# A change to a kernel

A Trainium2 kernel in raw Bass. Each change is traced through the code before it is run; then its result is given, and at the end why.

## The inputs

From the reference program:

~~~python
kernel_name = 'mk_recurrent_d2_jaxref_r8_8e7c6c'
~~~

The reference program's inputs, by name, type and shape:

~~~text
L0_attn_x: float32 [1, 2048, 128]
L0_attn_Wq: float32 [128, 128]
L0_attn_bq: float32 [128]
L0_attn_Wk: float32 [128, 128]
L0_attn_bk: float32 [128]
L0_attn_Wv: float32 [128, 128]
L0_attn_bv: float32 [128]
L0_ffn_Wqkv: float32 [384, 128]
L0_ffn_bqkv: float32 [384]
L0_ffn_Wo: float32 [128, 128]
L0_ffn_bo: float32 [128]
L0_ffn_g1: float32 [128]
L0_ffn_be1: float32 [128]
L0_ffn_g2: float32 [128]
L0_ffn_be2: float32 [128]
L0_ffn_Wg: float32 [8, 128]
L0_ffn_W1: float32 [8, 128, 512]
L0_ffn_b1: float32 [8, 512]
L0_ffn_W2: float32 [8, 512, 128]
L0_ffn_b2: float32 [8, 128]
L1_attn_W_qkv: float32 [128, 384]
L1_attn_W_out: float32 [128, 128]
L1_ffn_g1: float32 [128]
L1_ffn_g2: float32 [128]
L1_ffn_Wq: float32 [128, 128]
L1_ffn_Wkc: float32 [32, 128]
L1_ffn_Wvc: float32 [32, 128]
L1_ffn_Wo: float32 [128, 128]
L1_ffn_Wr: float32 [8, 128]
L1_ffn_expert_bias: float32 [8]
L1_ffn_sW1: float32 [128, 128]
L1_ffn_sW2: float32 [128, 128]
L1_ffn_sW3: float32 [128, 128]
L1_ffn_eW1: float32 [8, 128, 128]
L1_ffn_eW2: float32 [8, 128, 128]
L1_ffn_eW3: float32 [8, 128, 128]
~~~

## The kernel

This version passes the check below. Parts that the changes do not touch are left out, as marked.

~~~python
import math
from contextlib import ExitStack
import concourse.bass as bass
from concourse import mybir
P = 128
T = 2048
NT = T // P
D = 128
F32 = mybir.dt.float32
F32R = mybir.dt.float32r
BF16 = mybir.dt.bfloat16
I32 = mybir.dt.int32
# ... lines 13 to 16 left out
E0 = 8
# ... lines 18 to 20 left out
WINDOWS = -(-(NT + E0 - 1) // GROUP) * GROUP
# ... lines 22 to 33 left out
HM = 4
DM = D // HM
SCM = float(DM) ** -0.5
# ... lines 37 to 71 left out
EARLY = 9
TG = 4
NG = NT // TG
class Region:
    def __init__(self, tensor, size):
        self.tensor, self.size, self.at = tensor, size, 0
    def reset(self, at=0):
        self.at = at
# ... lines 80 to 92 left out
        self.engine, self.sem, self.n = engine, sem, 0
# ... lines 94 to 104 left out
    one = a[:, bass.ds(i, 1)]
# ... lines 106 to 124 left out
    at, found = 0, []
# ... lines 126 to 129 left out
def bass_recurrent_two_layers(nc, A, out):
    with ExitStack() as ctx:
        def sb(name, shape, dt=F32):
            return ctx.enter_context(nc.sbuf_tensor(name, shape, dt))
        def sem(name):
            return ctx.enter_context(nc.semaphore(name))
        ps = ctx.enter_context(nc.psum_tensor("ps", [P, 8, 512], F32))
        slots_in = nc.dram_tensor("slots_in", [WINDOWS * P, D], F32, kind="Internal").ap()
        slots_out = nc.dram_tensor("slots_out", [WINDOWS * P, D], F32, kind="Internal").ap()
        chunk_sums = nc.dram_tensor("chunk_sums", [NC, 2 * D], F32, kind="Internal").ap()
        region = Region(sb("region", [P, REGION]), REGION)
        x = sb("x", [P, NT, D])
        xn = sb("xn", [P, NT, D])
        xnT = sb("xnT", [P, T])
        qT = region.take(T)
        kT = region.take(T)
        v = region.take(NT, D)
        vfT = region.take(T)
# ... lines 148 to 154 stand in the diff
        b1_col = sb("b1_col", [P, E0, FC0])
        w1 = region.take(E0, F0)
        w2 = region.take(E0, FC0, D)
        b2_row = region.take(E0, D)
        ident = sb("ident", [P, P])
        ones = sb("ones", [P, P])
        before = sb("before", [P, P])
# ... lines 162 to 174 left out
        lg = sb("lg", [P, NT, E0])
# ... lines 176 to 184 left out
        base = sb("base", [P, E0])
        slot_f = sb("slot_f", [P, NT])
        slot = sb("slot", [P, NT], U32)
# ... lines 188 to 198 left out
        bq_col = sb("bq_col", [P, 1])
# ... lines 200 to 208 left out
        yT = xn[:, :, :].rearrange("p t d -> p (t d)")
# ... lines 210 to 219 left out
        each_group = [slice(TG * g, TG * (g + 1)) for g in range(NG)]
# ... lines 221 to 279 left out
        s_x = [sem(f"s_x{g}") for g in range(NG)]
        s_w0 = sem("s_w0"); s_rows0 = sem("s_rows0"); s_wexp = sem("s_wexp")
        s_const = sem("s_const"); s_zero = sem("s_zero"); s_zeroed = sem("s_zeroed")
        dve_step = sem("dve_step"); pool_step = sem("pool_step"); act_step = sem("act_step")
        var_ready = [sem(f"var{n}_ready") for n in range(5)]
        rstd_ready = [sem(f"rstd{n}_ready") for n in range(5)]
# ... lines 286 to 292 stand in the diff
        xg_loaded = sem("xg_loaded"); xg_turned = sem("xg_turned"); xgT_ready = sem("xgT_ready")
        h_done = sem("h_done"); even_ready = sem("even_ready"); odd_ready = sem("odd_ready"); w1s_ready = sem("w1s_ready")
        o_done = sem("o_done"); og_ready = sem("og_ready"); og_stored = sem("og_stored")
        gathered = [sem(f"gathered{g}") for g in range(NG)]
# ... lines 297 to 318 left out
        def window_experts(engine, i):
            _, e = nc.values_load_multi_w_load_instructions(
                wexp[0:1, bass.ds(i * GROUP, GROUP)], engines=(engine,), min_val=0, max_val=E0 - 1,
                skip_runtime_bounds_check_because="wexp is a count of experts, and taken to at most E0 - 1")
# ... lines 323 to 327 left out
        probs_before = lambda i: i + max(0, i - small)
        prob_flat = prob.rearrange("p a b -> p (a b)")
        prob_of = lambda i: prob_flat[:, i % 4 * (T // 2):][:, 0:(i + 1) * P] if i < small else prob[:, i % 2, 0:(i + 1) * P]
# ... lines 331 to 343 stand in the diff
                 EARLY + 4: [("scaled", 2), ("scaled", 3), ("inputs", 2), ("inputs", 3), ("gate", 0), ("gate", 1), ("gate", 2), ("gate", 3)],
                 EARLY + 5: [("whole", 0), ("whole", 1), ("whole", 2), ("whole", 3), ("gated", 0), ("gated", 1), ("gated", 2)],
                 EARLY + 6: [("gated", 3), ("xn1", 0), ("xn1", 1), ("xn1", 2), ("xn1", 3)]}
        late_order = [("scores", EARLY), ("scores", EARLY + 1)]
        for i in range(EARLY, NT):
            late_order.append(("values", i))
            if i + 2 < NT:
# ... lines 351 to 357 stand in the diff
        A_FILLS = dict(zip(("proj", "turn"), (a for a, _ in cuts([16, sum(i // 4 + 1 for i in range(NT))]))))
        beside = {0: [("turn1", 1)], 1: [("k1", 1), ("q1", 1), ("expand", 1)], 2: [("v1", 1), ("turn1", 2)],
# ... lines 360 to 388 left out
        drains = dict(turn1=1, k1=1, q1=1, v1=2, qkv=1, kaT=1, cum=1, cross=1, query=1)
# ... lines 390 to 400 left out
        def _(sp):
            for g, r in enumerate(each_group):
                sp.dma_start(x[:, r, :], A["x"].rearrange("(t p) d -> p t d", p=P)[:, r, :]).then_inc(s_x[g], 16)
            sp.dma_start(w0[:, :], A["w0"]).then_inc(s_w0, 16)
            sp.dma_start(cols0[:, :], A["cols0"]).then_inc(s_w0, 16)
            sp.dma_start(wgT[:, :], A["wgT"]).then_inc(s_w0, 16)
            sp.dma_start(rows0[:, :], A["rows0"].partition_broadcast(P)).then_inc(s_rows0, 16)
            sp.wait_ge(s_zero, 1)
            sp.dma_start(slots_in.rearrange("(w p) d -> p w d", p=P),
                         zeros[:, :].unsqueeze(1).broadcast_to([P, WINDOWS, D])).then_inc(s_zeroed, 16)
# ... lines 411 to 419 left out
            sp.wait_ge(scattered, 16 * NT)
# ... lines 421 to 423 left out
            with sp.Fori(1, GROUPS) as i:
                sp.wait_ge(xg_turned, i)
                sp.dma_start(xg[:, :, :], rin[:, bass.ds(i * GROUP, GROUP), :]).then_inc(xg_loaded, 16)
                sp.wait_ge(og_ready, i * GROUP)
                sp.dma_start(rout[:, bass.ds((i - 1) * GROUP, GROUP), :], og[:, :, :]).then_inc(og_stored, 16)
# ... lines 429 to 442 left out
        def _(pool):
# ... lines 444 to 463 left out
            def inverse_deviation(n, g, eps):
                r = each_group[g]
                pool.wait_ge(var_ready[n], TG * (g + 1))
                link(pool.tensor_scalar(vare[:, r], mv[:, r, 1], eps, None, ALU.add))
                if n < 1:
                    pool.tensor_tensor(rstd[:, r], vare[:, r], mhalf[:, r], ALU.pow).then_inc(rstd_ready[n], 1)
                else:
                    link(pool.tensor_tensor(rstd[:, r], vare[:, r], mhalf[:, r], ALU.pow))
                    link(pool.tensor_tensor(shift[:, r], mv[:, r, 0], rstd[:, r], ALU.mult))
                    pool.tensor_scalar(shift[:, r], shift[:, r], -1.0, None, ALU.mult).then_inc(rstd_ready[n], 1)
            def inverse_root(n, g, eps):
                r = each_group[g]
                pool.wait_ge(var_ready[n], TG * (g + 1))
                link(pool.tensor_tensor(msq[:, r], mv[:, r, 0], mv[:, r, 0], ALU.mult))
                link(pool.tensor_tensor(msq[:, r], msq[:, r], mv[:, r, 1], ALU.add))
                link(pool.tensor_scalar(vare[:, r], msq[:, r], eps, None, ALU.add))
                pool.tensor_tensor(rstd[:, r], vare[:, r], mhalf[:, r], ALU.pow).then_inc(rstd_ready[n], 1)
            for g in range(NG):
                inverse_deviation(0, g, 1e-5)
# ... lines 483 to 493 stand in the diff
            link(pool.memset(pair_ones[:, :], 0.0))
            for h in range(2):
# ... lines 496 to 498 left out
            link.mark(pool.tensor_copy(ident_b[:, :], ident[:, :]))
# ... lines 500 to 511 left out
                                        base=0, pattern=[[-D1, HG]], channel_multiplier=1))
                link(pool.affine_select(out=m_, in_=m_, compare_op=ALU.is_ge, fill=0.0,
                                             base=D1 - 1, pattern=[[D1, HG]], channel_multiplier=-1))
# ... lines 515 to 526 stand in the diff
                    pool.indirect_dma_start(out=moe[:, t, :], out_offset=None, in_=slots_out[:, :],
                                            in_offset=bass.IndirectOffsetOnAxis(ap=slot[:, t:t + 1], axis=0)).then_inc(gathered[g], 16)
            for g in range(NG):
                gather(g)
            pool.wait_ge(s_w1, 80)
            pool.tensor_scalar(wmq, wmq, rg1_col, None, ALU.mult).then_inc(wmq_ready, 1)
            pool.memset(vz[:, :, :, :], 0.0).then_inc(zeros_ready, 1)
            for n in (2, 3):
                for g in range(NG):
                    inverse_deviation(n, g, 1e-5)
            pool.wait_ge(rstd_ready[3], NG)
# ... lines 538 to 541 left out
            pool.wait_ge(x1_ready, NG)
# ... lines 543 to 557 left out
            def cross_product(g):
# ... lines 559 to 561 left out
                pool.tensor_tensor(qk[:, g % 2, :].rearrange("p (c s) -> p c s", s=CS),
                                   q1T[:, tokens(g)].rearrange("p (c s) -> p c s", s=CS),
                                   cums[:, 0, GC * g:GC * (g + 1)].unsqueeze(2).broadcast_to([P, GC, CS]), ALU.mult).then_inc(qk_ready, 1)
# ... lines 565 to 567 left out
            def cross_added(g):
                pool.wait_ge(cv_ready, 2 * g + 2)
                pool.wait_ge(n_ready, 2 * g + 2)
                pool.tensor_tensor(o1T[:, tokens(g)], o1T[:, tokens(g)], crossT[:, tokens(g)], ALU.add).then_inc(o1_ready, 1)
            def cross_weighted(g):
# ... lines 573 to 575 left out
                pool.tensor_tensor(c_, c_, v_, ALU.mult).then_inc(cv_ready, 1)
                pool.wait_ge(cv_ready, 2 * g + 1)
                pool.tensor_tensor(c_, c_, v_, ALU.add).then_inc(cv_ready, 1)
            steps = dict(expand=expand_keys, split=split_keys, product=cross_product, weighted=cross_weighted, added1=cross_added)
# ... lines 580 to 597 left out
            def low_rows(g):
                pool.wait_ge(xh_ready, g + 1)
                pool.tensor_tensor(xl[g], xnT[:, tokens(g)], xh[g].bitcast(F32), ALU.subtract).then_inc(xl_ready, 1)
# ... lines 601 to 625 left out
            def finish(n, some):
                pool.wait_ge(g1_ready, n + 1)
                pool.tensor_tensor(y[:, some, :], y[:, some, :], s0[:, some, :], ALU.mult).then_inc(prod_ready, 1)
                pool.wait_ge(prod_ready, n + 1)
                pool.tensor_tensor(y[:, some, :], y[:, some, :], x[:, some, :], ALU.add).then_inc(fin_ready, 1)
# ... lines 631 to 636 left out
        def _(dve):
# ... lines 638 to 644 left out
            def normalise(n, g, src, dst, ready=None):
                dve.wait_ge(var_ready[n], TG * (g + 1))
                dve.wait_ge(rstd_ready[n], g + 1)
                for t in range(TG * g, TG * (g + 1)):
                    ins = dve.tensor_scalar(dst[:, t, :], src[:, t, :], mv[:, t, 0:1], rstd[:, t:t + 1],
                                            ALU.subtract, ALU.mult)
                    if ready is None:
                        link.mark(ins)
                    else:
# ... lines 654 to 670 stand in the diff
                dve.wait_ge(d_filled, k + 1)
                dve.wait_ge(y0_ready, g + 1)
                dve.tensor_tensor(y[:, each_group[g], :], bank(k % 2).rearrange("p (t d) -> p t d", t=TG),
                                  y[:, each_group[g], :], ALU.add).then_inc(d_drained, 1)
                dve.wait_ge(d_drained, k + 1)
                variances(1, g, y)
            def norm(g):
                r = each_group[g]
                dve.wait_ge(yn_ready, TG * (g + 1))
# ... lines 680 to 689 stand in the diff
                link(dve.tensor_tensor(lg[:, :, :], lg[:, :, :], down_e[:, :, :], ALU.mult))
                link(dve.tensor_reduce(best[:, :], lg[:, :, :], AX.X, ALU.max))
                dve.tensor_tensor(onehot[:, :, :].rearrange("p e t -> p t e"), down_e[:, :, :],
                                  best[:, :].unsqueeze(2).broadcast_to([P, NT, E0]), ALU.is_equal).then_inc(onehot_ready, 1)
            def places(_):
                k = attention_fill["ranks", 0]
                dve.wait_ge(d_filled, k + 1)
                in_tile = bank(k % 2)[:, 0:NT * E0].rearrange("p (e t) -> p e t", e=E0)
                of_tile = bank(k % 2)[:, NT * E0:2 * NT * E0].rearrange("p (e t) -> p e t", e=E0)
# ... lines 699 to 702 left out
                dve.sem_inc(d_drained, 1)
# ... lines 704 to 712 left out
                dve.tensor_copy(slot[:, :], slot_f[:, :]).then_inc(slot_ready, 1)
                link(dve.tensor_tensor(wcmp[:, :, :], end[:, :].unsqueeze(1).broadcast_to([P, WINDOWS, E0]), wstart[:, :, :], ALU.is_le))
                link(dve.tensor_reduce(wexp_f[:, :], wcmp[:, :, :], AX.X, ALU.add))
                dve.tensor_scalar(wexp[:, :], wexp_f[:, :], float(E0 - 1), None, ALU.min).then_inc(wexp_ready, 1)
            def row_max(i):
# ... lines 718 to 730 left out
            def attention_out(i):
                k = attention_fill["values", i]
                dve.wait_ge(prob_ready, probs_before(i + 1))
                if i >= small:
                    link(dve.tensor_tensor(rsum[:, i, 0:1], rsum[:, i, 0:1], rsum[:, i, 1:2], ALU.add))
                link(dve.reciprocal(rinv[:, i:i + 1], rsum[:, i, 0:1]))
# ... lines 737 to 744 stand in the diff
            dve.wait_ge(s_wexp, 64)
            dve.wait_ge(wexp_ready, 1)
            def rows_turned(i):
                dve.wait_ge(xg_turned, i + 1)
                if not isinstance(i, int) or i > 0:
                    dve.wait_ge(h_done, i * GROUP)
                dve.tensor_copy(xgT[:, :, :], bank(0).rearrange("p (b d) -> p b d", b=GROUP)).then_inc(xgT_ready, 1)
            def mix(i, first=False, more=True):
# ... lines 753 to 763 left out
                for b in range(GROUP):
                    if b % 2 == 0:
                        dve.wait_ge(o_done, i * 2 + b // 2 + 1)
                    dve.tensor_tensor(og[:, b, :], bank(1 + 5 * (b // 2))[:, b * D:(b + 1) * D], b2_row[:, e[b], :], ALU.add).then_inc(og_ready, 1)
# ... lines 768 to 777 left out
            def gate_inputs(g):
# ... lines 779 to 781 left out
                dve.tensor_tensor(moe[:, r, :], moe[:, r, :], rows(be2_row, TG), ALU.add).then_inc(z_ready, 1)
# ... lines 783 to 787 left out
            def gated(g):
                r = each_group[g]
                dve.wait_ge(d_drained, attention_fill["values", TG * g + TG - 1] + 1)
                link(dve.scalar_tensor_tensor(out=moe[:, r, :], in0=moe[:, r, :], scalar=0.5, in1=s0[:, r, :],
                                              op0=ALU.mult, op1=ALU.mult))
                dve.tensor_tensor(x[:, r, :], x[:, r, :], moe[:, r, :], ALU.add).then_inc(x1_ready, 1)
                dve.wait_ge(x1_ready, g + 1)
                variances(3, g, x)
            steps = dict(scores=row_max, values=attention_out, added=experts_added, inputs=gate_inputs, whole=gate_whole, gated=gated)
# ... lines 797 to 799 left out
            def drain1(stage, g, dst, src):
                dve.wait_ge(f_filled, fill_of[stage, g] + 1)
                return dve.tensor_copy(dst, src)
            def turned1(g):
                drain1("turn1", g, xnT[:, tokens(g)], bank(1)).then_inc(f_drained, 1)
# ... lines 805 to 877 left out
            def shared_divided(i):
                dve.wait_ge(om_read, OSTEPS * i + 2)
                dst = at(om, i).rearrange("p (h d) -> p h d", h=HM)
# ... lines 881 to 887 left out
            steps = dict(turn1=turned1, q1=queries1, v1=values1, split=high_keys, kaT=keys_turned, xsum=chunk_sums, cum=cumulated,
# ... lines 889 to 984 left out
            def expert_rows(j, e):
# ... lines 986 to 990 left out
                dve.tensor_tensor(h1T[:, n_ % 2, :], sg[:, n_ % 2, :], bank(2 * (n_ % 2) + 1), ALU.mult).then_inc(h1T_ready, 1)
            def add_expert(j, e):
# ... lines 993 to 995 left out
                for t in range(q_):
# ... lines 997 to 1000 left out
                    dve.scalar_tensor_tensor(out=a_, in0=bank(4 + n_ % 2)[:, t * P:(t + 1) * P], scalar=c_, in1=a_,
                                             op0=ALU.mult, op1=ALU.add).then_inc(e_read, 1)
            def finish(some):
                dve.wait_ge(g1_ready, NCH + 1)
                link(dve.tensor_tensor(y[:, some, :], y[:, some, :], s0[:, some, :], ALU.mult))
                dve.tensor_tensor(y[:, some, :], y[:, some, :], x[:, some, :], ALU.add).then_inc(last_ready, 1)
# ... lines 1007 to 1059 left out
                    if j == 3 and e == 1:
                        combined(each_group[3])
            finish(halves[1])
# ... lines 1063 to 1097 stand in the diff
                    act.wait_ge(nmax_ready, i + 1)
                    if i >= small:
                        act.wait_ge(d_filled, attention_fill["values", i - 2] + 1)
                    elif i >= 4:
                        act.wait_ge(d_filled, attention_fill["values", i - 4] + 1)
                act.activation(prob_of(i)[:, a:b], scores_of(i)[:, a:b], ACT.Exp, bias=nmax[:, i:i + 1],
                               accum_out=rsum[:, i, piece:piece + 1]).then_inc(prob_ready, 1)
            pieces_of = lambda i: [(i, piece) for piece in range(2 if i >= small else 1)]
            turn = [A_FILLS["turn"]]
            def turned(i, blocks):
                for b in blocks:
                    k = turn[0]
                    n = min(4, i + 1 - b) * P
                    act.wait_ge(a_filled, k + 1)
                    act.activation(probT[:, k % 2, 0:n], bank(2 + k % 2)[:, 0:n], ACT.Copy).then_inc(a_drained, 1)
                    turn[0] += 1
            waiting = []
            def score(i):
                waiting.extend(pieces_of(i))
                if i < 2 or i == EARLY:
                    while waiting:
                        exponents(*waiting.pop(0))
            def value(i):
                blocks = range(0, i + 1, 4)
                turned(i, blocks[:2])
                if waiting:
                    exponents(*waiting.pop(0))
                turned(i, blocks[2:3])
# ... lines 1126 to 1132 stand in the diff
            def odd_windows(i, first=False):
                e = window_experts(mybir.EngineType.Activation, i)
                if not first:
                    act.wait_ge(o_done, i * 2)
                for b in (1, 3):
                    act.wait_ge(h_done, i * GROUP + b + 1)
                    for c in range(FC0):
                        ins = act.activation(hT[:, b, c * P:(c + 1) * P], bank(2 + b)[:, c * P:(c + 1) * P], ACT.Relu,
                                             bias=b1_col[:, e[b], c:c + 1])
                    ins.then_inc(odd_ready, 1)
            def weights_copied(i):
                e = window_experts(mybir.EngineType.Activation, i)
                for b in range(GROUP):
                    act.activation(w1s[:, b, :], w1[:, e[b], :], ACT.Copy).then_inc(w1s_ready, 1)
# ... lines 1147 to 1154 left out
            def gate(g):
                r = each_group[g]
                act.wait_ge(z_ready, g + 1)
                act.activation(gt[:, r, :], moe[:, r, :], ACT.Tanh, scale=0.5).then_inc(g_ready, 1)
            steps = dict(scores=score, values=value, gate=gate,
# ... lines 1160 to 1164 left out
            def keys1(g):
                if g == 0:
                    act.wait_ge(mask_ready, 1)
                    act.wait_ge(k0_filled, 1)
                    for h in range(HG):
                        ins = act.activation(k4[:, 0, :, h, :], bank(2).rearrange("p (c s) -> p c s", s=CS), ACT.Copy,
                                             scale=mask4[:, h:h + 1])
# ... lines 1172 to 1176 left out
                act.activation(kraw[:, :], bank(1), ACT.Copy).then_inc(f_drained, 1)
            def values1(g):
# ... lines 1179 to 1183 left out
                act.activation(vz[0:CS, g % 2, :, :].rearrange("p n (x h d) -> p n x h d", x=3, h=2)[:, :, 0:3:2, 0, :],
                               bank(1)[0:CS, :].rearrange("p (n e d) -> p n e d", e=2, d=D1), ACT.Copy).then_inc(f_drained, 1)
            def projected1(u):
# ... lines 1187 to 1189 left out
                for n in range(2):
                    ins = act.activation(qkv[:, 2 * u + n, :], bank(1)[:, W3 * n:W3 * (n + 1)], ACT.Copy,
                                         scale=rstdq[:, 2 * u + n:2 * u + n + 1])
                ins.then_inc(f_drained, 1)
            def expert_halves(e):
                act.activation(eh[e], e13[:, e, :], ACT.Copy).then_inc(eh_ready, 1)
            def cross(g):
                act.wait_ge(f_filled, fill_of["cross", g] + 1)
                act.activation(crossT[:, tokens(g)], bank(1), ACT.Tanh, scale=0.5 * SC1).then_inc(f_drained, 1)
            def chunk_exponents(i):
                act.wait_ge(s_read, i + 1)
                act.activation(sm[:, i % 2, :, :], sm[:, i % 2, :, :], ACT.Exp, scale=SC1).then_inc(p_ready, 1)
            def chunk_turned(i):
# ... lines 1203 to 1205 left out
                act.activation(p1T[:, :, :], ps[:, 2:4, :].rearrange("p b (n c) -> p (b n) c", c=P), ACT.Copy).then_inc(pT_ready, 1)
                if i + 1 < NT:
                    chunk_exponents(i + 1)
            def queries(i, parity, first=False):
# ... lines 1210 to 1212 left out
                act.activation(qm[0:R_ROWS, parity, :], bank(7)[0:R_ROWS, :], ACT.Copy).then_inc(qm_ready, 1)
            def maxima(i, parity):
                act.wait_ge(m_turned, i + 1)
                act.activation(qr[0:M_ROWS, parity, :], bank(7)[0:M_ROWS, :], ACT.Copy).then_inc(mr_ready, 1)
            def probabilities(i, t, first):
# ... lines 1218 to 1226 left out
                act.activation(pm[:, t // 2, t % 2 * HM * P:(t % 2 + 1) * HM * P], bank(SCORE_BANKS[n % 3]), ACT.Exp,
                               scale=SCM).then_inc(p_whole, 1)
# ... lines 1229 to 1233 left out
            def query_tile(i, parity, first=False):
# ... lines 1235 to 1238 left out
                act.activation(qtile2[:, parity, :, DM:2 * DM].bitcast(F32R), q, ACT.Copy).then_inc(tile_ready, 1)
            def first_queries(i):
                act.wait_ge(f_filled, fill_of["query", i] + 1)
                act.activation(qm[0:R_ROWS, i, :], bank(1)[0:R_ROWS, :], ACT.Copy).then_inc(f_drained, 1)
            act.wait_ge(s_w1, 80)
            steps = dict(k1=keys1, v1=values1, qkv=projected1, cross=cross, query=first_queries,
# ... lines 1245 to 1252 left out
            def rows1_projected(g):
                act.wait_ge(s1_filled, g + 1)
                act.activation(s0[:, each_group[g], :].rearrange("p t d -> p (t d)"), bank(7), ACT.Copy).then_inc(s1_ready, 1)
            def outputs_turned(g):
                act.wait_ge(omT_filled, g + 1)
                act.activation(xnT[:, tokens(g)], bank(7), ACT.Copy).then_inc(omT_ready, 1)
            def scaled_rows(g, some):
                act.wait_ge(rstd_ready[4], g + 1)
                act.wait_ge(omT_ready, g + 1)
                for t in some:
                    act.activation(om[:, TG * g + t, :], xn[:, TG * g + t, :], ACT.Copy,
                                   scale=rstd[:, TG * g + t:TG * g + t + 1]).then_inc(nx_ready, 1)
            def rows_turned1(g):
                act.wait_ge(nxT_filled, g + 1)
                act.activation(xnT[:, tokens(g)], bank(7), ACT.Copy, scale=rg2_col).then_inc(nxT_ready, 1)
            def high_rows(g):
                act.wait_ge(nxT_ready, g + 1)
                act.activation(xh[g], xnT[:, tokens(g)], ACT.Copy).then_inc(xh_ready, 1)
            drained = dict(s1=rows1_projected, omT=outputs_turned, nxT=rows_turned1)
# ... lines 1272 to 1303 left out
            def finish(tiles):
                act.wait_ge(e_read, added_by(tiles.stop))
                act.activation(y[:, tiles, :], xn[:, tiles, :], ACT.Silu).then_inc(g1_ready, 1)
# ... lines 1307 to 1328 left out
        def _(pe):
            def d_fill(k):
                if k >= 2:
                    pe.wait_ge(d_drained, k - 1)
                return bank(k % 2)
            def a_fill(k):
                if k >= 2:
# ... lines 1336 to 1364 stand in the diff
                for t in range(4 * g, 4 * g + 4):
                    ins = pe.matmul(o[:, P * (t % 4):P * (t % 4 + 1)], vfT[:, P * t:P * (t + 1)], W["o"], start=True, stop=True)
# ... lines 1367 to 1382 stand in the diff
                oh = onehot[:, :, :].rearrange("p e t -> p (e t)")
                pe.matmul(o[:, 0:NT * E0], before[:, :], oh, start=True, stop=True)
                pe.matmul(o[:, NT * E0:2 * NT * E0], ones[:, :], oh, start=True, stop=True).then_inc(d_filled, 1)
            turns = [A_FILLS["turn"]]
            def scores(i):
                n = (i + 1) * P
                if i == 0:
                    pe.wait_ge(a_drained, A_FILLS["turn"])
# ... lines 1391 to 1400 left out
            def turn_probs(i, b):
# ... lines 1402 to 1407 left out
                ins.then_inc(a_filled, 1)
                turns[0] += 1
                return k
            def weigh(i, b, k, o):
                pe.wait_ge(a_drained, k + 1)
# ... lines 1413 to 1415 left out
                if b + 4 > i:
                    ins.then_inc(d_filled, 1)
            def values(i):
                o = d_fill(attention_fill["values", i])
                last = None
                for b in range(0, i + 1, 4):
                    k = turn_probs(i, b)
                    if last is not None:
# ... lines 1424 to 1430 stand in the diff
            pe.wait_ge(wexp_ready, 1)
            pe.wait_ge(s_wexp, 64)
            pe.wait_ge(d_drained, attention_fill["values", EARLY - 1] + 1)
            pe.wait_ge(prob_ready, probs_before(EARLY))
# ... lines 1435 to 1480 left out
            pe.wait_ge(d_drained, D_FILLS["attention"] + len(attention_fill))
            pe.wait_ge(a_drained, A_FILLS["turn"] + sum(i // 4 + 1 for i in range(NT)))
# ... lines 1483 to 1487 left out
            def turn_next(g):
                o = fill("turn1", g)
                for t in range(TG):
                    pe.wait_ge(xn_ready, NT + TG * g + t + 1)
                    ins = pe.transpose(o[:, P * t:P * (t + 1)], xn[:, TG * g + t, :], ident[:, :])
                ins.then_inc(f_filled, 1)
            def keys1(g):
                if g == 0:
                    pe.wait_ge(f_drained, drained_by["turn1", 0])
                    pe.matmul(bank(2), wk1, xnT[:, tokens(0)], start=True, stop=True).then_inc(k0_filled, 1)
                    return
                pe.matmul(fill("k1", g), wk1, xnT[:, tokens(g)], start=True, stop=True).then_inc(f_filled, 1)
            def queries1(g):
                pe.matmul(fill("q1", g), wq1, xnT[:, tokens(g)], start=True, stop=True).then_inc(f_filled, 1)
# ... lines 1502 to 1664 left out
            steps = dict(turn1=turn_next, k1=keys1, q1=queries1, v1=values1, qkv=project1, kaT=turn_keys, cum=cumulate, cross=cross,
# ... lines 1666 to 1673 left out
            def project_rows(g):
                pe.wait_ge(o1_ready, g + 1)
                o = seven(s1_ready, g + 1)
                for t in range(TG):
                    ins = pe.matmul(o[:, P * t:P * (t + 1)], o1T[:, P * (TG * g + t):P * (TG * g + t + 1)], wout1, start=True, stop=True)
                ins.then_inc(s1_filled, 1)
# ... lines 1680 to 1741 left out
            def project(j, e):
                n_ = j * ES + e
                pe.wait_ge(h1T_ready, n_ + 1)
                if n_ >= 2:
                    pe.wait_ge(e_read, (n_ - 1) * (CH // P))
                for t in range(CH // P):
                    ins = pe.matmul(bank(4 + n_ % 2)[:, t * P:(t + 1) * P], h1T[:, n_ % 2, t * P:(t + 1) * P], e2[:, e, :],
                                    start=True, stop=True)
                ins.then_inc(e_filled, 1)
            pe.wait_ge(el_ready, ES)
            for j in range(NCH):
                for e in range(ES + 1):
# ... lines 1754 to 1760 left out
                    if e >= 1:
                        project(j, e - 1)
def layouts(np, i):
    c = np.ascontiguousarray
    a = {k: np.asarray(v) for k, v in i.items()}
    D_ = a["L0_attn_Wq"].shape[0]
# ... lines 1767 to 1773 stand in the diff
        b1=c(a["L0_ffn_b1"].reshape(8, 4, 128).transpose(2, 0, 1)),
        w2=c(a["L0_ffn_W2"].reshape(8, 4, 128, D_).transpose(2, 0, 1, 3)),
        b2=c(a["L0_ffn_b2"].reshape(-1)),
        wl1=c(np.concatenate([a["L1_attn_W_qkv"], a["L1_attn_W_out"], a["L1_ffn_Wq"].T, a["L1_ffn_Wkc"].T, a["L1_ffn_Wvc"].T,
                              a["L1_ffn_Wo"].T, a["L1_ffn_Wr"].T], axis=1)),
        g1c=c(np.stack([a["L1_ffn_g1"], a["L1_ffn_g2"]], axis=1)),
        rows1=c(a["L1_ffn_expert_bias"]),
        e13=c(np.concatenate([np.concatenate([a["L1_ffn_sW1"][None], a["L1_ffn_eW1"]]),
                              np.concatenate([a["L1_ffn_sW3"][None], a["L1_ffn_eW3"]])], axis=1).transpose(2, 0, 1)),
        e2=c(np.concatenate([a["L1_ffn_sW2"][None], a["L1_ffn_eW2"]]).transpose(2, 0, 1)),
    )
def kernel(**inputs):
# ... lines 1786 to 1789 left out
    shape = tuple(inputs["L0_attn_x"].shape)
# ... lines 1791 to 1796 left out
~~~

## The check

Each version is built for the chip and then run in the instruction-level simulator with its race detector on. The run must end, and the outputs must be finite and agree with the reference within bounds. A version can fail by a data race, a semaphore race, a deadlock, NaN or inf, wrong values, a read of memory that it has not written, or a refusal by the build. The simulator fills memory that was never written with NaN and refuses most reads of bytes that still belong to an earlier tile.

## Change 1, to the kernel above

~~~diff
--- before.py
+++ after.py
@@ -148,7 +148,7 @@
         y = sb("y", [P, NT, D])
         s0 = sb("s0", [P, NT, D])
         w0 = sb("w0", [P, 5 * D])
-        cols0 = sb("cols0", [P, 3])
+        cols0 = sb("cols0", [P, 5])
         rows0 = sb("rows0", [P, 6 * D])
         bv_row, bo_row, g1_row, be1_row, g2_row, be2_row = (rows0[:, n * D:(n + 1) * D] for n in range(6))
         wgT = sb("wgT", [P, E0])
@@ -286,7 +286,7 @@
         xn_ready = sem("xn_ready"); bq_ready = sem("bq_ready")
         d_filled = sem("d_filled"); d_drained = sem("d_drained")
         a_filled = sem("a_filled"); a_drained = sem("a_drained")
-        y0_ready = sem("y0_ready"); yn_ready = sem("yn_ready")
+        logits_filled = sem("logits_filled"); y0_ready = sem("y0_ready"); yn_ready = sem("yn_ready")
         y_ready = sem("y_ready"); onehot_ready = sem("onehot_ready")
         slot_ready = sem("slot_ready"); scattered = sem("scattered"); wexp_ready = sem("wexp_ready")
         score_done = sem("score_done"); nmax_ready = sem("nmax_ready"); prob_ready = sem("prob_ready")
@@ -331,13 +331,18 @@
         def bank(n):
             return ps[:, n, :]
         small = NT // 2
-        early_order = [("mha", 0), ("mha", 1), ("mha", 2), ("norm", 0), ("mha", 3), ("project", 0), ("norm", 1), ("norm", 2), ("norm", 3)]
-        early_order += [("turn_y", g) for g in range(NG)]
-        early_order += [("scores", 0), ("scores", 1), ("logits", 0), ("values", 0), ("scores", 2), ("values", 1), ("ranks", 0)]
-        for i in range(2, EARLY):
-            if i + 1 < EARLY:
-                early_order.append(("scores", i + 1))
+        early_order = [("mha", g) for g in range(NG)]
+        early_order += [("yn", 0), ("k", 0), ("k", 1), ("turn_y", 0), ("norm", 0), ("yn", 1), ("k", 2), ("k", 3), ("turn_y", 1), ("norm", 1),
+                        ("logits", 0), ("yn", 2), ("q", 0), ("q", 1), ("turn_y", 2), ("norm", 2), ("logits", 1), ("yn", 3), ("q", 2),
+                        ("turn_y", 3), ("logits", 2), ("logits", 3), ("q", 3)]
+        early_order += [("v", g) for g in range(NG)]
+        early_order += [("router", 0), ("norm", 3), ("scores", 0), ("scores", 1)]
+        for i in range(EARLY):
+            if i + 2 < EARLY:
+                early_order.append(("scores", i + 2))
             early_order.append(("values", i))
+            if i == 0:
+                early_order.append(("ranks", 0))
         after = {EARLY + 1: [("added", 0), ("added", 1)],
                  EARLY + 2: [("added", 2), ("added", 3)],
                  EARLY + 3: [("scaled", 0), ("scaled", 1), ("inputs", 0), ("inputs", 1)],
@@ -351,7 +356,7 @@
                 late_order.append(("scores", i + 2))
             late_order += after.get(i, [])
         attention_fill = {stage: NG + n for n, stage in enumerate(
-            b for b in early_order + late_order if b[0] in ("values", "mha", "turn_y", "logits", "ranks"))}
+            b for b in early_order + late_order if b[0] in ("values", "mha", "turn_y", "ranks"))}
         D_FILLS = dict(zip(
             ("xnT", "attention"),
             (a for a, _ in cuts([4, len(attention_fill)]))))
@@ -483,11 +488,23 @@
             pool.wait_ge(s_w0, 48)
             pool.tensor_scalar(bq_col[:, :], cols0[:, 2:3], float(D) ** -0.5, None, ALU.mult).then_inc(bq_ready, 1)
             pool.wait_ge(s_rows0, 16)
-            for g, r in enumerate(each_group):
-                pool.wait_ge(xn_ready, TG * (g + 1))
+            def rows_and_bias(g):
+                r = each_group[g]
                 pool.tensor_tensor(y[:, r, :], xn[:, r, :], rows(bo_row, TG), ALU.add).then_inc(y0_ready, 1)
-            for g in range(NG):
+            pool.wait_ge(xn_ready, NT)
+            rows_and_bias(0)
+            rows_and_bias(1)
+            rows_and_bias(2)
+            inverse_deviation(1, 0, 1e-5)
+            rows_and_bias(3)
+            for g in range(1, NG):
                 inverse_deviation(1, g, 1e-5)
+            pool.wait_ge(slot_ready, 1)
+            pool.wait_ge(y_ready, NT)
+            pool.wait_ge(s_zeroed, 16)
+            for t in range(NT):
+                pool.indirect_dma_start(out=slots_in[:, :], out_offset=bass.IndirectOffsetOnAxis(ap=slot[:, t:t + 1], axis=0),
+                                        in_=y[:, t, :], in_offset=None).then_inc(scattered, 16)
             link.mark(pool.memset(amask[:, :], 0.0))
             link.mark(pool.memset(mask4[:, :], 1.0))
             link.mark(pool.memset(head_blocks[:, :], 1.0))
@@ -515,12 +532,6 @@
             link.mark(pool.tensor_copy(amask_b[:, :], amask[:, :]))
             link.wait()
             pool.sem_inc(mask_ready, 1)
-            pool.wait_ge(slot_ready, 1)
-            pool.wait_ge(y_ready, NT)
-            pool.wait_ge(s_zeroed, 16)
-            for t in range(NT):
-                pool.indirect_dma_start(out=slots_in[:, :], out_offset=bass.IndirectOffsetOnAxis(ap=slot[:, t:t + 1], axis=0),
-                                        in_=y[:, t, :], in_offset=None).then_inc(scattered, 16)
             pool.wait_ge(og_stored, 16 * GROUPS)
             def gather(g):
                 for t in range(TG * g, TG * (g + 1)):
@@ -654,17 +665,12 @@
                         ins.then_inc(ready, 1)
                 if ready is None:
                     link.wait()
-            def drain(k, dst):
-                dve.wait_ge(d_filled, k + 1)
-                dve.tensor_copy(dst, bank(k % 2)[:, 0:dst.free_size()] if len(dst.shape) == 2 else bank(k % 2)).then_inc(d_drained, 1)
-            for g in range(NG + 2):
+            for g in range(NG + 1):
                 if g < NG:
                     dve.wait_ge(s_x[g], 16)
                     variances(0, g, x)
-                if 0 <= g - 1 < NG:
+                if g >= 1:
                     normalise(0, g - 1, x, xn, xn_ready)
-                if g - 2 >= 0:
-                    drain(D_FILLS["xnT"] + g - 2, xnT[:, 512 * (g - 2):512 * (g - 1)])
             dve.wait_ge(s_rows0, 16)
             def residual(g):
                 k = attention_fill["mha", g]
@@ -680,10 +686,8 @@
                 link(dve.tensor_tensor(y[:, r, :], y[:, r, :], rows(g1_row, TG), ALU.mult))
                 dve.tensor_tensor(y[:, r, :], y[:, r, :], rows(be1_row, TG), ALU.add).then_inc(y_ready, TG)
             def router(_):
-                k = attention_fill["logits", 0]
-                dve.wait_ge(d_filled, k + 1)
-                dve.tensor_copy(lg[:, :, :], bank(k % 2)[:, 0:NT * E0].rearrange("p (t e) -> p t e", t=NT)).then_inc(d_drained, 1)
-                dve.wait_ge(d_drained, k + 1)
+                dve.wait_ge(logits_filled, NG)
+                link(dve.tensor_copy(lg[:, :, :], bank(7)[:, 0:NT * E0].rearrange("p (t e) -> p t e", t=NT)))
                 dve.wait_ge(s_const, 1)
                 link(dve.tensor_reduce(best[:, :], lg[:, :, :], AX.X, ALU.max))
                 link(dve.tensor_tensor(lg[:, :, :], lg[:, :, :], best[:, :].unsqueeze(2).broadcast_to([P, NT, E0]), ALU.is_equal))
@@ -737,8 +741,11 @@
                 dve.wait_ge(d_filled, k + 1)
                 dve.scalar_tensor_tensor(out=s0[:, i, :], in0=bank(k % 2)[:, 0:D], scalar=rinv[:, i:i + 1], in1=bv_row,
                                          op0=ALU.mult, op1=ALU.add).then_inc(d_drained, 1)
-            turned_y = lambda g: drain(attention_fill["turn_y", g], yT[:, 512 * g:512 * (g + 1)])
-            steps = dict(scores=row_max, values=attention_out, mha=residual, norm=norm, turn_y=turned_y, logits=router, ranks=places)
+            def turned_y(g):
+                k = attention_fill["turn_y", g]
+                dve.wait_ge(d_filled, k + 1)
+                dve.tensor_scalar(yT[:, 512 * g:512 * (g + 1)], bank(k % 2), cols0[:, 3:4], cols0[:, 4:5], ALU.mult, ALU.add).then_inc(d_drained, 1)
+            steps = dict(scores=row_max, values=attention_out, mha=residual, norm=norm, turn_y=turned_y, router=router, ranks=places)
             for stage, i in early_order:
                 if stage in steps:
                     steps[stage](i)
@@ -1063,35 +1070,37 @@
         @block.scalar
         def _(act):
             act.preload_act_table(ACT.Exp)
-            act.wait_ge(s_w0, 48)
-            dst = [vfT, kT, qT]
-            def projected(n):
-                for g in range(4):
-                    k = A_FILLS["proj"] + 4 * n + g
-                    act.wait_ge(a_filled, k + 1)
-                    if n == 2:
-                        act.wait_ge(bq_ready, 1)
-                        act.activation(dst[n][:, 512 * g:512 * (g + 1)], bank(2 + k % 2), ACT.Identity,
-                                       bias=bq_col[:, :], scale=float(D) ** -0.5).then_inc(a_drained, 1)
-                    elif n < 2:
-                        act.activation(dst[n][:, 512 * g:512 * (g + 1)], bank(2 + k % 2), ACT.Identity,
-                                       bias=cols0[:, n:n + 1], scale=1.0).then_inc(a_drained, 1)
-                    else:
-                        act.activation(v[:, 4 * g:4 * g + 4, :].rearrange("p t d -> p (t d)"), bank(2 + k % 2),
-                                       ACT.Copy).then_inc(a_drained, 1)
+            def projected(n, g):
+                dst = [vfT, kT, qT]
+                k = A_FILLS["proj"] + 4 * n + g
+                act.wait_ge(a_filled, k + 1)
+                if n == 2:
+                    act.wait_ge(bq_ready, 1)
+                    act.activation(dst[n][:, 512 * g:512 * (g + 1)], bank(2 + k % 2), ACT.Identity,
+                                   bias=bq_col[:, :], scale=float(D) ** -0.5).then_inc(a_drained, 1)
+                elif n < 2:
+                    act.activation(dst[n][:, 512 * g:512 * (g + 1)], bank(2 + k % 2), ACT.Identity,
+                                   bias=cols0[:, n:n + 1], scale=1.0).then_inc(a_drained, 1)
+                else:
+                    act.activation(v[:, 4 * g:4 * g + 4, :].rearrange("p t d -> p (t d)"), bank(2 + k % 2),
+                                   ACT.Copy).then_inc(a_drained, 1)
+            def rows_turned(g):
+                k = D_FILLS["xnT"] + g
+                act.wait_ge(d_filled, k + 1)
+                act.activation(xnT[:, 512 * g:512 * (g + 1)], bank(k % 2), ACT.Copy).then_inc(d_drained, 1)
             def normalise(n, g, src, dst, ready):
                 act.wait_ge(rstd_ready[n], g + 1)
                 for t in range(TG * g, TG * (g + 1)):
                     act.activation(dst[:, t, :], src[:, t, :], ACT.Identity, bias=shift[:, t:t + 1],
                                    scale=rstd[:, t:t + 1]).then_inc(ready, 1)
-            projected(0)
-            projected(1)
-            normalise(1, 0, y, y, yn_ready)
-            normalise(1, 1, y, y, yn_ready)
-            projected(2)
-            normalise(1, 2, y, y, yn_ready)
-            normalise(1, 3, y, y, yn_ready)
-            projected(3)
+            for g in range(NG - 1):
+                rows_turned(g)
+            act.wait_ge(s_w0, 48)
+            projected(0, 0)
+            projected(0, 1)
+            rows_turned(NG - 1)
+            projected(0, 2)
+            projected(0, 3)
             def exponents(i, piece):
                 a, b = 1024 * piece, min(1024 * (piece + 1), (i + 1) * P)
                 if piece == 0:
@@ -1126,7 +1135,8 @@
                 while waiting:
                     exponents(*waiting.pop(0))
                 turned(i, blocks[3:])
-            steps = dict(scores=score, values=value)
+            steps = dict(scores=score, values=value, yn=lambda g: normalise(1, g, y, y, yn_ready), k=lambda g: projected(1, g),
+                         q=lambda g: projected(2, g), v=lambda g: projected(3, g))
             for stage, i in early_order:
                 if stage in steps:
                     steps[stage](i)
@@ -1336,29 +1346,31 @@
                     pe.wait_ge(a_drained, k - 1)
                 return bank(2 + k % 2)
             pe.wait_ge(s_const, 1)
-            def turn(k0, src, ready):
-                for g in range(4):
-                    o = d_fill(k0 + g)
-                    for t in range(4 * g, 4 * g + 4):
-                        if ready is not None:
-                            pe.wait_ge(ready, t + 1)
-                        ins = pe.transpose(o[:, P * (t % 4):P * (t % 4 + 1)], src[:, t, :], ident[:, :])
-                    ins.then_inc(d_filled, 1)
-            turn(D_FILLS["xnT"], xn, xn_ready)
+            W = dict(q=w0[:, 0:D], k=w0[:, D:2 * D], v=w0[:, 2 * D:3 * D], vf=w0[:, 3 * D:4 * D], o=w0[:, 4 * D:5 * D])
+            def turn(g):
+                o = d_fill(D_FILLS["xnT"] + g)
+                for t in range(TG * g, TG * (g + 1)):
+                    pe.wait_ge(xn_ready, t + 1)
+                    ins = pe.transpose(o[:, P * (t % 4):P * (t % 4 + 1)], xn[:, t, :], ident[:, :])
+                ins.then_inc(d_filled, 1)
+            def project(n, w, g):
+                pe.matmul(a_fill(4 * n + g), w, xnT[:, 512 * g:512 * (g + 1)], start=True, stop=True).then_inc(a_filled, 1)
+            def project_values(g):
+                o = a_fill(12 + g)
+                for t in range(4 * g, 4 * g + 4):
+                    ins = pe.matmul(o[:, P * (t % 4):P * (t % 4 + 1)], xnT[:, P * t:P * (t + 1)], W["v"], start=True, stop=True)
+                ins.then_inc(a_filled, 1)
+            def project_rows(g):
+                pe.wait_ge(d_drained, D_FILLS["xnT"] + g + 1)
+                project(0, W["vf"], g)
+            for g in range(NG - 1):
+                turn(g)
             pe.wait_ge(s_w0, 48)
-            W = dict(q=w0[:, 0:D], k=w0[:, D:2 * D], v=w0[:, 2 * D:3 * D], vf=w0[:, 3 * D:4 * D], o=w0[:, 4 * D:5 * D])
-            for g in range(4):
-                pe.wait_ge(d_drained, D_FILLS["xnT"] + g + 1)
-                pe.matmul(a_fill(g), W["vf"], xnT[:, 512 * g:512 * (g + 1)], start=True, stop=True).then_inc(a_filled, 1)
-            def project(_):
-                for n, w in ((4, W["k"]), (8, W["q"])):
-                    for g in range(4):
-                        pe.matmul(a_fill(n + g), w, xnT[:, 512 * g:512 * (g + 1)], start=True, stop=True).then_inc(a_filled, 1)
-                for g in range(4):
-                    o = a_fill(12 + g)
-                    for t in range(4 * g, 4 * g + 4):
-                        ins = pe.matmul(o[:, P * (t % 4):P * (t % 4 + 1)], xnT[:, P * t:P * (t + 1)], W["v"], start=True, stop=True)
-                    ins.then_inc(a_filled, 1)
+            project_rows(0)
+            project_rows(1)
+            turn(NG - 1)
+            project_rows(2)
+            project_rows(3)
             def mha(g):
                 o = d_fill(attention_fill["mha", g])
                 pe.wait_ge(a_drained, g + 1)
@@ -1367,16 +1379,15 @@
                 ins.then_inc(d_filled, 1)
             def turn_y(g):
                 o = d_fill(attention_fill["turn_y", g])
-                pe.wait_ge(y_ready, TG * (g + 1))
+                pe.wait_ge(yn_ready, TG * (g + 1))
                 for t in range(4 * g, 4 * g + 4):
                     ins = pe.transpose(o[:, P * (t % 4):P * (t % 4 + 1)], y[:, t, :], ident[:, :])
                 ins.then_inc(d_filled, 1)
-            def logits(_):
-                o = d_fill(attention_fill["logits", 0])
-                pe.wait_ge(d_drained, attention_fill["turn_y", NG - 1] + 1)
-                for t in range(NT):
-                    ins = pe.matmul(o[:, E0 * t:E0 * (t + 1)], yT[:, P * t:P * (t + 1)], wgT[:, :], start=True, stop=True)
-                ins.then_inc(d_filled, 1)
+            def logits(g):
+                pe.wait_ge(d_drained, attention_fill["turn_y", g] + 1)
+                for t in range(TG * g, TG * (g + 1)):
+                    ins = pe.matmul(bank(7)[:, E0 * t:E0 * (t + 1)], yT[:, P * t:P * (t + 1)], wgT[:, :], start=True, stop=True)
+                ins.then_inc(logits_filled, 1)
             def ranks(_):
                 pe.wait_ge(onehot_ready, 1)
                 o = d_fill(attention_fill["ranks", 0])
@@ -1424,7 +1435,8 @@
                         weigh(i, *last, o)
                     last = (b, k)
                 weigh(i, *last, o)
-            steps = dict(scores=scores, values=values, mha=mha, project=project, turn_y=turn_y, logits=logits, ranks=ranks)
+            steps = dict(scores=scores, values=values, mha=mha, turn_y=turn_y, logits=logits, ranks=ranks, v=project_values,
+                         k=lambda g: project(1, W["k"], g), q=lambda g: project(2, W["q"], g))
             for stage, i in early_order:
                 if stage in steps:
                     steps[stage](i)
@@ -1767,7 +1779,8 @@
     return dict(
         x=c(a["L0_attn_x"].reshape(-1, D_)),
         w0=c(np.concatenate([a["L0_attn_Wq"].T, a["L0_attn_Wk"].T, a["L0_attn_Wv"].T, a["L0_ffn_Wqkv"][2 * D_:].T, a["L0_ffn_Wo"].T], axis=1)),
-        cols0=c(np.stack([a["L0_ffn_bqkv"][2 * D_:], a["L0_attn_bk"], a["L0_attn_bq"]], axis=1)),
+        cols0=c(np.stack([a["L0_ffn_bqkv"][2 * D_:], a["L0_attn_bk"], a["L0_attn_bq"],
+                          a["L0_ffn_g1"], a["L0_ffn_be1"]], axis=1)),
         rows0=c(np.concatenate([a["L0_attn_bv"], a["L0_ffn_bo"], a["L0_ffn_g1"], a["L0_ffn_be1"], a["L0_ffn_g2"], a["L0_ffn_be2"]])),
         wgT=c(a["L0_ffn_Wg"].T),
         w1=c(a["L0_ffn_W1"].transpose(1, 0, 2)),
~~~

### Trace

1. Inventory in diff order.
   - `cols0` grows from [P, 3] to [P, 5]. Semaphore `logits_filled` is new.
   - `early_order` is rewritten: k, q, v and yn become stages, logits is split in four, scores run two ahead, and `logits` leaves `attention_fill`.
   - Pool: `y0` rows are reordered behind `xn_ready >= 16`. The scatter moves ahead of the mask building.
   - DVE: the `xnT` drains are removed, `router` reads bank 7, and `turned_y` scales by `cols0[:, 3:4]` and adds `cols0[:, 4:5]`.
   - ACT: `rows_turned` drains banks 0 and 1 into `xnT` and increments `d_drained`. `projected` goes per group.
   - PE: `turn`, `project` and `logits` go per group, and `turn_y` waits on `yn_ready`.
   - `layouts` adds two columns to `cols0`.

2. The first fills. PE `turn(0)`, `turn(1)` and `turn(2)` use fills 0, 1, 2, in banks 0, 1, 0; fill 2 waits `d_drained >= 1`. ACT `rows_turned(g)` waits `d_filled >= g + 1`, writes `xnT` and increments `d_drained`. `project_rows(0)` waits `d_drained >= 1`, and `turn(3)` waits `>= 2` for bank 1. `project_rows(3)` waits 4. ACT runs turned 0, 1, 2, then proj 0, 1, then turned 3, proj 2, 3. PE issues project 0 and 1 before `turn(3)`, so the two orders agree and no cycle forms.

3. Can `d_drained`, now incremented by ACT and DVE, be met by the wrong increment? ACT supplies values 1 to 4. The first DVE increment is in `residual(0)`, which needs `d_filled >= 5`, from mha(0) as fill 4. PE issues mha(0) only after `project_rows(3)` saw `d_drained >= 4`. Thus all ACT increments precede every DVE one.

4. Fill numbers: mha 4 to 7, turn_y 8 to 11, values(0) 12, ranks 13, values(1) 14. PE executes them in that order. DVE drains residual 0 to 3, turned_y 0 to 3, attention_out(0), places. `d_fill(12)` waits 11, which is turned_y(2), the earlier tenant of bank 0. `d_fill(13)` waits 12, turned_y(3), for bank 1. Removing logits leaves no gap in the count, since `router` no longer increments `d_drained`.

5. The A fills. PE order gives k as 4 to 7, q as 8 to 11, v as 12 to 15, with turn_y and logits between. ACT order is yn0, k0, k1, yn1, k2, k3, yn2, q0, q1, yn3, q2, q3, v. k2 is fill 6 and waits `a_drained >= 5`, ACT's k0. `turn_y(1)` waits `yn_ready >= 8`, and yn1 needs only Pool's second deviation. q0 is fill 8 and waits 7, ACT's k2. q2 waits 9, ACT's q0. v3 is fill 15 and waits 14. `scores(0)` still waits `a_drained >= 16`. No cycle is found.

6. Could Pool block DVE? Pool does rows 0, 1, 2 and then `inverse_deviation(1, 0)`, which waits `var_ready[1] >= 4` from residual(0). That needs only `y0_ready >= 1` and mha(0). Rows 3 follow, then residual(3). mha(2) waits `d_drained >= 5`, residual(0). The chain moves forward.

7. `yT` is a view of `xn`, so `turned_y(0)` overwrites xn tiles 0 to 3. Could Pool still be reading them for `y`, or PE for transposes? Pool's read raises `y0_ready`. It passes through residual, `var_ready`, `rstd_ready`, `yn_ready`, PE turn_y and `d_filled` before DVE writes. PE's transposes of xn precede on the same PE queue, whose matmuls complete in program order by the Trainium skill's TensorE page. Both are ordered.

8. `y` is now transposed before the affine step, while `norm(g)` rewrites it in place. Could norm(0) start while PE reads `y`? DVE's list places `("turn_y", g)` before `("norm", g)` for every g, and norm 3 comes after the router. `turned_y` waits `d_filled`, incremented by the last transpose of that group. So the reads end first. The transposed value has the feature on the partition, so a per-partition g1 and be1 reproduce what norm writes to `y`.

9. Does DVE see `cols0` loaded? DVE itself waits `s_rows0`, not `s_w0`. PE waits `s_w0 >= 48`, all three loads, before `project_rows(0)`, and `turned_y` waits a later PE increment. That orders the DMA. The operand is one PSUM tensor plus two fp32 [P, 1] scalars of equal dtype, which is legal for VectorE. `layouts` stacks five columns in the order used. The code sizing the DRAM argument is left out.

10. Logits. PE writes bank 7 columns 0 to 127 in four groups, each after its turned_y drain; `start=True` clears bits but not data, so earlier columns survive. `router` waits `logits_filled >= 4`, and `link` orders the copy to `lg` before the reduction. `yT` and `lg` are fp32, as before.

11. Can scores hit bank 7 while router still reads it? `scores(0)` and `scores(1)` on PE have no printed wait on the router. The lines with `scores_of` and its banks are left out. Scores 0 spans 128 columns and scores 1 spans 256, each less than a bank. A full row of 2048 columns takes four banks, and banks 0 to 3 are taken by the d and a fills, so banks 4 to 7 hold scores. With small rows up to 1024 columns, pairs 4-5 and 6-7 would place score 1 in bank 6. Any later score that waits on a probability is behind DVE's row maxima, which DVE issues after router. No printed line shows an overlap; the exact banks stay unseen.

12. Scores two ahead. `exponents(8)` runs in ACT's `value(6)` after `blocks[:2]` = 0, 4, the whole of i = 6, and waits for values(6) on `d_filled`. PE can finish values(6) with those turns. `exponents(7)` in value(5) waits values(3). Both progress. Prob slots are protected by these waits; the PE reuse wait in scores lies in omitted lines.

13. Scatter moved before the masks. It needs `slot_ready`, `y_ready >= 16` and `s_zeroed`. `slot_ready` needs ranks and values(0). The printed waiter on `mask_ready` is layer 1's `keys1`, so no printed cycle goes through the masks. Building masks later only delays them.

14. Names: PE's `project`, `project_rows` and ACT's lambdas are bound before the early loop, and later redefinitions follow it. No printed caller of the removed `drain` remains.

15. Weighing. Nothing printed shows a fault. The riskiest new access is the bank 7 read by router beside scores 0 and 1, whose banks are not printed; next is the `norm` rewrite of `y`, closed by `dve.wait_ge(d_filled, k + 1)` in `turned_y`. The forecast is a pass, with the remaining doubt on unseen bank and wait lines.

Verdict before the run: it passes the check (chance of passing: 80 in 100).

### Result

The version failed with a data race.

~~~text
RaceCondition: Serialization hazard (Pool instruction with Q7 core 4 reading SBUF partitions 64-79 then Pool instruction with Q7 core 0 reading SBUF partitions 64-79): the earlier instruction completes at semaphore $135 >= 256 and engine Pool has only waited for $135 >= 0 when the current instruction issues; two Q7 cores both reading, or both writing, the same 16 SBUF partitions at the same time can corrupt data and hang the Pool engine (seen on trn2 hardware). Make the Pool engine wait for the earlier instruction's completion before it issues the current one.
Earlier instruction:
I-240 :  PL DMACopy out=[dt.float32@slots_in_set:[[128, 3072], [1, 128]]] in=[dt.float32@y_set+1920:[[2048, 128], [1, 128]], dt.uint32@slot_set+15:[[16, 128], [1, 1]], R[Pool_last_index_238]] queue=qPoolDynamic mode=Copy oob_is_err=True cce_op=AluOpType.bypass single_packet=False ant_dge_precooked=False  update:S[scattered]+=16
Current instruction:
I-260 :  PL TensorScalarAffineSelect out=[dt.float32@amask_set+4096:[[64, 64], [1, 64]]] in=[R[Pool_val_-936146447_261], dt.float32@amask_set+4096:[[64, 64], [1, 64]]] base=0 pattern=[[-1, 64]] channel_multiplier=1 compare_op=AluOpType.is_ge fill_value=nan  update:S[pool_step]++1
~~~

## Trying a fix

The message pairs the last scatter, I-240, which reads `slot` on partitions 64-79 through Q7 core 4, with I-260, a select on `amask` that starts at partition 64. Cores count from the operand's start partition, so core 0 serves 64-79 there. I-240 completes at `scattered` >= 16 * 16 = 256; Pool has waited for 0. The change moved the scatter loop from below `link.wait()` to just above the mask building. The masks' `link` waits cover only compute instructions, and `scattered` is waited on by SP alone in the printed lines. One repair is for Pool to wait for all 16 scatters before an instruction starts at another partition. The `amask` select is in left-out lines, so the wait goes before the first mask memset, which also covers the other mask selects. The gathers follow `link.wait()`, so the mask instructions are complete before them.

~~~diff
--- before.py
+++ after.py
@@ -506,4 +506,5 @@
                 pool.indirect_dma_start(out=slots_in[:, :], out_offset=bass.IndirectOffsetOnAxis(ap=slot[:, t:t + 1], axis=0),
                                         in_=y[:, t, :], in_offset=None).then_inc(scattered, 16)
+            pool.wait_ge(scattered, 16 * NT)
             link.mark(pool.memset(amask[:, :], 0.0))
             link.mark(pool.memset(mask4[:, :], 1.0))
~~~

The wait for 256 counts every scatter, so no scatter is in flight when any mask instruction issues. The scatters' own needs, `slot_ready`, `y_ready` and `s_zeroed`, are met before the loop, and no printed waiter on `mask_ready` feeds them, so no cycle arises. The early scatter stays. The remaining risk is a fault that this one hid, mainly bank 7 between `router` and the scores, whose banks are left out. A pass is expected. Chance of passing: 84 in 100.

The patched version passed the check.

The run confirms that Pool's wait for all sixteen scatters removes the reported hazard and that no second fault in the check lay behind it; the patched version was not run on a chip. The patch cures the fault and keeps the scatters ahead of the masks. It gives up any overlap of scatters and mask building, the first memsets included. Whether those memsets could stay in front of the wait was not tried.

## Why change 1 failed

The deciding rule is in the message: two Q7 cores must not both read, or both write, the same 16 partitions at the same time, and the message asks Pool to wait for the earlier instruction's completion before it issues the later one. The Trainium skill's page "GPSIMD Engine Reference" adds that consecutive Pool instructions are no barrier between cores, though for stale reads.

Before the change, the masks ended in `link.wait()` ahead of the scatters, and `pool.wait_ge(og_stored, 16 * GROUPS)` followed them.

The hazard is real on trn2. Whether this kernel meets it on a chip is not run.

The trace in hindsight. Step 13 went wrong. It asked only whether the earlier scatters close a wait cycle, and ended "Building masks later only delays them." It did not ask what the mask instructions run beside.

The printed code showed the difference. The `og_stored` wait that used to follow the scatters on Pool counts stores that the sync queue issues after `sp.wait_ge(scattered, 16 * NT)`, so Pool's next work came after the scatters. The move put the masks between the scatters and that wait. That a mask starts at another partition than 0 shows in the message; that operand's definition is left out.

Step 11's bank assignment is guessed from unprinted lines, and step 15 ranked bank 7 as the riskiest access. Its "Nothing printed shows a fault" passed over what can be read in the diff: no wait for `scattered` stands between the scatters and the first mask memset. Step 9's `s_w0` ordering and the fill counts of steps 2 to 5 stand.

To carry over. When a Pool instruction, an indirect DMA included, is moved in front of other Pool instructions, look for a later one whose operand starts at another partition, so that different Q7 cores would both read, or both write, the same 16 partitions. Check that Pool has waited for the earlier one's completion before it issues that one, for example on its own semaphore or through a chain of waits such as the one by `og_stored`, or that an explicit drain of Pool stands between.
